# A change to a kernel

A Trainium2 kernel in raw Bass. Each change is traced through the code before it is run; then its result is given, and at the end why.

## The inputs

The reference program's inputs, by name, type and shape:

~~~text
x: float32 [16, 128, 256]
ctx_1024: float32 [16, 128, 256]
mask_Bx1xSxS2_ff0: float32 [16, 1, 128, 128]
L0_xattn_sa_ln_g: float32 [256]
L0_xattn_sa_ln_b: float32 [256]
L0_xattn_sa_in_w: float32 [768, 256]
L0_xattn_sa_in_b: float32 [768]
L0_xattn_sa_out_w: float32 [256, 256]
L0_xattn_sa_out_b: float32 [256]
L0_xattn_ca_q_ln_g: float32 [256]
L0_xattn_ca_q_ln_b: float32 [256]
L0_xattn_ca_kv_ln_g: float32 [256]
L0_xattn_ca_kv_ln_b: float32 [256]
L0_xattn_ca_in_w: float32 [768, 256]
L0_xattn_ca_in_b: float32 [768]
L0_xattn_ca_out_w: float32 [256, 256]
L0_xattn_ca_out_b: float32 [256]
L0_xattn_moe_ln_g: float32 [256]
L0_xattn_moe_ln_b: float32 [256]
L0_xattn_router_w: float32 [8, 256]
L0_xattn_router_b: float32 [8]
L0_xattn_e_fc1_w: float32 [8, 1024, 256]
L0_xattn_e_fc1_b: float32 [8, 1024]
L0_xattn_e_fc2_w: float32 [8, 256, 1024]
L0_xattn_e_fc2_b: float32 [8, 256]
L1_xattn_in_proj_w: float32 [768, 256]
L1_xattn_in_proj_b: float32 [768]
L1_xattn_out_w: float32 [256, 256]
L1_xattn_out_b: float32 [256]
L1_xattn_score_w: float32 [1, 256]
L1_xattn_score_b: float32 [1]
L2_xattn_ln1_w: float32 [256]
L2_xattn_ln2_w: float32 [256]
L2_xattn_Wq: float32 [256, 1024]
L2_xattn_Wk: float32 [256, 256]
L2_xattn_Wv: float32 [256, 256]
L2_xattn_Wo: float32 [1024, 256]
L2_xattn_Wgate: float32 [256, 1024]
L2_xattn_Wup: float32 [256, 1024]
L2_xattn_Wdown: float32 [1024, 256]
L3_xattn_Wq: float32 [256, 256]
L3_xattn_bq: float32 [256]
L3_xattn_Wk: float32 [256, 256]
L3_xattn_bk: float32 [256]
L3_xattn_Wv: float32 [256, 256]
L3_xattn_bv: float32 [256]
L3_xattn_Wo: float32 [256, 256]
L3_xattn_bo: float32 [256]
L3_xattn_ln_gamma: float32 [256]
L3_xattn_ln_beta: float32 [256]
~~~

## The kernel

This version passes the check below. Parts that the changes do not touch are left out, as marked.

~~~python
from contextlib import ExitStack
import numpy as np
import concourse.bass as bass
from concourse import mybir
F32 = mybir.dt.float32
ALU = mybir.AluOpType
ACT = mybir.ActivationFunctionType
AX = mybir.AxisListType.X
P = 128
B = 16
D = 256
C = D // P
GB = 4
G = B // GB
NT = GB * P
H = 16
DH = D // H
E = 8
FF = 1024
FC = FF // P
HD = 64
NKV = 4
HALF = HD // 2
NSTEP = B
# ... lines 25 to 30 stand in the diff
Q_EPS = 1e-5
RMS_EPS = 1e-6
COLS = ["sa_g", "sa_b", "sa_bq", "sa_bk", "sa_bv", "cq_g", "cq_b", "ck_g", "ck_b", "ca_bq", "ca_bk", "ca_bv",
# ... lines 34 to 41 left out
def build(nc, A, out):
    with ExitStack() as ctx:
        def sb(name, shape, dt=F32):
            return ctx.enter_context(nc.sbuf_tensor(name, shape, dt))
        def sem(name):
            return ctx.enter_context(nc.semaphore(name))
# ... lines 48 to 53 left out
        cols = sb("cols", [P, 2 * len(COLS)])
        rows = sb("rows", [P, len(ROWS), D])
        fc1b = sb("fc1b", [P, E * FC])
        rw = sb("rw", [P, C, E])
# ... lines 58 to 64 stand in the diff
        ranks = shape_c[:, 8 + P:8 + P + R]
# ... lines 66 to 75 stand in the diff
        ones_half = sb("ones_half", [P, 2, 2 * DH])
        route = sb("route", [P, 2 * D])
        out_bias = route[:, :].rearrange("p (k d) -> p k d", k=2)
        qk_bias = sb("qk_bias", [P, 4, 2, C])
# ... lines 80 to 85 left out
        rden = sb("rden", [P, 2, H])
        small = sb("small", [P, 64])
        pick_gate = sb("pick_gate", [P, 2, B])
        pick_row = sb("pick_row", [P, 2, B], mybir.dt.int32)
# ... lines 90 to 97 stand in the diff
            n = int(np.prod(shape))
            assert at + n <= W, (at, n)
            v = reg[:, at:at + n]
            if len(shape) == 1:
                return v
            names = "abcdefgh"[:len(shape)]
            return v.rearrange(f"p ({' '.join(names)}) -> p {' '.join(names)}",
                               **{k: s for k, s in zip(names[:-1], shape)})
        xn = view(0, [GB, D])
# ... lines 107 to 121 left out
        hT_a = view(18432, [C, NT])
        cT_a = view(19456, [C, NT])
# ... lines 124 to 137 left out
        xb = view(20480, [2, D])
        xbT = view(20992, [2, C, P])
        yb = view(21504, [2, D])
        h1 = w_ca[:, :, :].rearrange("p c n -> p (c n)").rearrange("p (k f n) -> p k f n", k=2, f=FC)
        picked = view(6144, [2, GB, D])
        l2w = 22016
        wq2 = view(l2w, [C, FF])
        wkv2 = view(l2w + 2048, [C, 2 * D])
        wo2 = view(l2w + 3072, [FC, D])
        wg2 = view(l2w + 5120, [C, FF])
        wu2 = view(l2w + 7168, [C, FF])
        wd2 = view(l2w + 9216, [FC, D])
        down_bias = view(l2w, [E * D])
        routed = view(l2w + 2048, [B, D])
# ... lines 152 to 159 left out
        scores4 = ctx.enter_context(nc.psum_tensor("scores4", [P, 4, 512], F32))
        banks = [scores4[:, i, :] for i in range(4)]
        banks += [ctx.enter_context(nc.psum_tensor(f"bank{i}", [P, 512], F32)) for i in range(4, 8)]
# ... lines 163 to 174 stand in the diff
                 "row_full", "row_ok", "bv_ok", "bias_ok", "pad_ok", "hx_ok", "hc_ok", "q_full0", "q_full1", "q_free0", "q_free1", "chain", "pchain", "const", "stats", "rstd_ok", "xn_ok",
                 "cn_ok", "summed", "divided", "scaled", "values_ok", "scored", "masked", "shifted", "maxed", "probs", "turned", "pt_ok", "biased",
                 "multiplied", "roped", "act_ok", "fc1_full", "fc1_free", "fc2_full", "y_ok",
                 "turned_in", "xb_ok", "routed", "picked_in", "taken", "measured", "keys_ok",
# ... lines 179 to 185 stand in the diff
        q_full = [M["q_full0"], M["q_full1"]]
        q_free = [M["q_free0"], M["q_free1"]]
# ... lines 188 to 209 left out
        def chained(eng, s):
            n = [0]
            def link(ins):
                n[0] += 1
# ... lines 214 to 225 stand in the diff
                    .then_inc(ld_x[g], 16)
                if g == 0:
                    sp.dma_start(w_sa[:], A["w_sa"].rearrange("(c p) n -> p c n", p=P)).then_inc(ld["sa"], 16)
        def small_loads(act):
            for t, n in ((cols, "cols"), (shape_c, "shape_c"), (rows, "rows"), (fc1b, "fc1b"), (rb, "rb"), (sbias, "sbias"),
                         (rope, "rope")):
                act.dma_start(t[:], A[n]).then_inc(ld["small"], 16)
            act.dma_start(rw[:], A["rw"].rearrange("(c p) e -> p c e", p=P)).then_inc(ld["small"], 16)
        def make_constants(pool):
            nc.gpsimd.memset(ident[:], 0.0).then_inc(M["const"], 1)
            nc.gpsimd.memset(ones[:], 1.0).then_inc(M["const"], 1)
            nc.gpsimd.memset(nhalf[:], -0.5).then_inc(M["const"], 1)
            pool.wait_ge(M["const"], 3)
            nc.gpsimd.affine_select(out=ident[:], in_=ident[:], compare_op=ALU.not_equal, fill=1.0, base=0,
                                    pattern=[[-1, P]], channel_multiplier=1).then_inc(M["const"], 1)
            nc.gpsimd.memset(ones_half[:, 0, 0:DH], 0.0).then_inc(M["const"], 1)
# ... lines 242 to 260 stand in the diff
            link(last)
            for j in batches:
# ... lines 263 to 401 left out
        def attention(stages, store=False, router=None):
            N, NG = B * len(stages), G * len(stages)
            AHEAD = 11
            FIRST, LAST = -AHEAD, N + 2
            def stage_of(g):
                return stages[g // G]
# ... lines 408 to 411 left out
            def group_at(t):
                return (t + 5) // 4, (t + 5) % 4
            def pair_out(t):
                return (t - 3) // 2 if 3 <= t < N + 3 and t % 2 == 1 else None
            def routed(step, t):
# ... lines 417 to 419 left out
            def has_results(t):
                return routed("logits", t) + routed_sets("count", t)
            END = LAST if router is None else router.set_slots["place"][-1] + 1
# ... lines 423 to 434 stand in the diff
                if g < NG and phase == 1 and cross(g):
                    in_a.append(("hc0", g))
                    in_b.append(("hc1", g))
                if g < NG and phase == 1 and not cross(g):
# ... lines 439 to 465 left out
            def await_moved(eng, name):
                h = home_of[name]
                eng.wait_ge(M[h + "_free"], homes[h].at[name] + 1)
# ... lines 469 to 478 left out
            def last_in_a(t):
                g, phase = group_at(t)
                return sum(1 for _, gg in in_a if gg < g) + (1 + phase if g < NG else 0)
            def batch(b):
# ... lines 483 to 489 stand in the diff
                def _(pe):
                    def turn(name, g, src, ok, n_ok):
                        bank = claim_home(pe, (name, g))
                        c = int(name[2])
                        if ok is not None:
                            pe.wait_ge(ok, n_ok)
                        for j in range(GB):
                            ins = nc.tensor.transpose(bank[:, j * P:(j + 1) * P], src(g, j)[:, c * P:(c + 1) * P], ident[:])
                        ins.then_inc(full((name, g)), 1)
                    def project(name, g, w0, src):
                        bank = claim_home(pe, (name, g))
                        w = stage_of(g)["w"]
                        for c in range(C):
                            ins = nc.tensor.matmul(bank[:, :], w[:, c, w0:w0 + P], src[:, c, :], start=(c == 0), stop=(c == C - 1))
                        ins.then_inc(full((name, g)), 1)
                    def values(name, g):
                        bank = claim_home(pe, (name, g))
                        w = stage_of(g)["w"]
                        for jj in range(2):
                            j = 2 * int(name[1]) + jj
                            for c in range(C):
                                ins = nc.tensor.matmul(bank[:, jj * D:(jj + 1) * D], keys_from(g)[:, c, j * P:(j + 1) * P],
                                                       w[:, c, 2 * D:3 * D], start=(c == 0), stop=(c == C - 1))
                        ins.then_inc(full((name, g)), 1)
# ... lines 514 to 552 left out
                    def x_rows(g, j):
# ... lines 554 to 556 left out
                    def turn_ctx(name, g):
                        if stage_of(g)["kv"] == "norm":
                            turn(name, g, ctx_rows, M["hc_ok"], sum(GB for gg in range(g + 1) if stage_of(gg)["kv"] == "norm"))
                        else:
                            turn(name, g, ctx_rows, None, 0)
                    def value_bias(k, bank, done):
                        for n in stages[k]["loads"]:
                            pe.wait_ge(ld[n], 16)
                        pe.wait_ge(M["bv_ok"], C * (k + 1))
                        for c in range(C):
# ... lines 567 to 596 stand in the diff
                                    await_moved(pe, (n, (t + 1) // GB))
                            if t >= 1:
                                pe.wait_ge(M["p_ok"], t)
                            scores(t + 1)
                        if g < NG:
# ... lines 602 to 607 left out
                            if phase == 2:
                                if cross(g):
                                    await_moved(pe, ("hc0", g))
                                    await_moved(pe, ("hc1", g))
# ... lines 612 to 614 left out
                            if phase == 1 and not cross(g):
                                await_moved(pe, ("hx0", g))
                                await_moved(pe, ("hx1", g))
                                project("q1", g, P, hT_a)
                        if 0 <= t - 1 < N:
                            pe.wait_ge(M["p_ok"], t)
                            if t - 1 == 0:
                                pe.wait_ge(M["row_ok"], 1)
                                pe.wait_ge(M["pad_ok"], 1)
                            if t - 1 >= 1:
                                pe.wait_ge(M["o_ok"], t - 1)
                            if (t - 1) % GB == 0:
                                await_moved(pe, ("v0", (t - 1) // GB))
                                await_moved(pe, ("v1", (t - 1) // GB))
# ... lines 629 to 640 left out
                        if has_results(t):
                            bank = claim_home(pe, ("re", t))
                            for q in routed("logits", t):
                                await_moved(pe, ("rx", q))
# ... lines 645 to 664 left out
                        if g < NG and phase == 1:
                            await_moved(pe, ("hx0", g))
                            await_moved(pe, ("hx1", g))
# ... lines 668 to 672 left out
                    if router is not None:
                        router.totals(pe, claim_home(pe, ("rt", 0))).then_inc(full(("rt", 0)), 1)
                @block.scalar
                def _(act):
                    def normed(name, g):
                        bank = await_job(act, (name, g))
                        c = int(name[2])
                        q_norm, kv = stage_of(g)["q_norm"], stage_of(g)["kv"]
# ... lines 681 to 696 left out
                    def queries(name, g):
                        by_parity(name, g, Qs, head_rows, qk_bias[:, 2 * (g // G), :, :])
                    def keys(name, g):
                        by_parity(name, g, Ks, head_scale, qk_bias[:, 2 * (g // G) + 1, :, :])
                    def padded_values(name, g):
                        bank = await_job(act, (name, g))
                        v = int(name[1])
                        pairs = VP[:, g % 2, 2 * v:2 * v + 2, :, :].rearrange("p j h d -> p (j h d)")\
                            .rearrange("p (n s d) -> p n s d", s=4, d=DH)[:, :, 0:4:3, :]
                        nc.scalar.activation(pairs, bank[:, :].rearrange("p (n s d) -> p n s d", s=2, d=DH), ACT.Copy)\
                            .then_inc(free((name, g)), 1)
                    if first_program:
# ... lines 709 to 730 stand in the diff
                            if phase == 1 and cross(g):
                                normed("hc1", g)
                            if phase == 2 and cross(g):
                                queries("q1", g)
                            if phase == 3:
                                if g < 2:
                                    act.wait_ge(M["pad_ok"], g + 1)
                                padded_values("v0", g)
                            if phase == 1:
# ... lines 740 to 746 stand in the diff
                            if phase == 1 and cross(g):
                                normed("hc0", g)
                            if phase == 1 and not cross(g):
# ... lines 750 to 765 left out
                def _(pool):
                    link = chained(pool, M["pchain"])
                    n_stats = 0
                    if first_program:
                        make_constants(pool)
                        pool.wait_ge(M["const"], N_CONST)
                    for g in range(NG):
# ... lines 773 to 775 left out
                        for k in range(norms):
                            link(nc.gpsimd.tensor_scalar(ve[:, k, :], mv[:, k, :, 1], LN_EPS, 1.0, ALU.add, ALU.mult))
                            link(nc.gpsimd.tensor_tensor(rstd[:, k, :], ve[:, k, :], nhalf[:], ALU.pow))
                            if k == 0 and g > 0:
# ... lines 780 to 787 stand in the diff
                            for j in range(GB):
                                src, dst, ok = ((xres, xn_a, M["hx_ok"]), (ctxr, cn_a, M["hc_ok"]))[k]
                                nc.gpsimd.tensor_scalar(dst[:, j, :], src[:, (g % G) * GB + j, :], mv[:, k, j, 0:1],
                                                        rstd[:, k, j:j + 1], ALU.subtract, ALU.mult).then_inc(ok, 1)
                        if g % G == 0:
                            pool.wait_ge(M["row_ok"], g // G + 1)
                        for j in range(GB):
                            x = xres[:, (g % G) * GB + j, :]
                            pool.wait_ge(M["hx_ok"], GB * g + j + 1)
                            nc.gpsimd.tensor_tensor(x, x, out_bias[:, g // G, :], ALU.add).then_inc(M["biased"], 1)
                    for t in range(END):
                        for q in routed("stats", t):
                            router.centre(pool, link, q)
# ... lines 801 to 807 stand in the diff
                    def row_stats(n):
                        g, j = n // GB, n % GB
                        b = n % B
                        norms = 2 if stage_of(g)["kv"] == "norm" else 1
                        if g > 0 and j == 0:
                            dve.wait_ge(M["hx_ok"], GB * g)
                            if norms == 2 and stage_of(g - 1)["kv"] == "norm":
                                dve.wait_ge(M["hc_ok"], GB * (g % G))
                        if n < B and j == 0:
                            dve.wait_ge(ld_x[g], 16)
                        if n >= B:
                            await_moved(dve, ("y", (n - B) // 2))
                        ins = nc.vector.bn_stats(st[:, 0, j, :], xres[:, b, :])
                        if norms == 2:
                            dve.wait_ge(ld["ctx"], 16)
# ... lines 823 to 827 left out
                    for t in range(FIRST, END + 1):
# ... lines 829 to 875 left out
                        if t == FIRST + GB - 1:
                            if first_program:
                                dve.wait_ge(ld["small"], 16 * 8)
                                dve.wait_ge(M["const"], N_CONST)
                            for k, stage in enumerate(stages):
# ... lines 881 to 883 left out
                                q0, k0 = COLS.index(stage["bq"]) * 2, COLS.index(stage["bk"]) * 2
                                for s in range(2):
                                    nc.vector.tensor_scalar(qk_bias[:, 2 * k, s, :], cols[:, q0:q0 + C], head_rows[:, s:s + 1], None,
                                                            ALU.mult)
                                    nc.vector.tensor_scalar(qk_bias[:, 2 * k + 1, s, :], cols[:, k0:k0 + C], head_scale[:, s:s + 1],
                                                            spare_row[:, s:s + 1], ALU.mult, ALU.add).then_inc(M["bias_ok"], 1)
                            dve.wait_ge(M["rstd_ok"], 1)
                            for j in range(GB):
                                nc.vector.tensor_scalar(xn_a[:, j, :], xres[:, j, :], mv[:, 0, j, 0:1], rstd[:, 0, j:j + 1],
                                                        ALU.subtract, ALU.mult).then_inc(M["hx_ok"], 1)
# ... lines 894 to 899 stand in the diff
                        for q in routed("stats", t):
                            await_moved(dve, ("y", B // 2 + q))
                            router.stats(dve, link, q)
                        for k in routed_sets("place", t):
                            await_moved(dve, ("re", router.set_slots["count"][k]))
                            router.places(dve, link, k)
                        for k in routed_sets("rank", t):
                            await_moved(dve, ("re", t))
# ... lines 908 to 913 left out
                @block.sync
                def _(sp):
# ... lines 916 to 921 stand in the diff
                        for p in range(B // 2):
                            await_moved(sp, ("y", p))
# ... lines 924 to 926 left out
        def load_up(sp, j):
            e = sp.value_load(block_expert[0:1, j:j + 1], min_val=0, max_val=E - 1)
            sp.dma_start(up_w8[j % 2], A["fc1"][bass.ds(e * D, D), :].rearrange("(c p) f -> p c f", p=P)).then_inc(up_in[j % 2], 16)
# ... lines 930 to 941 stand in the diff
                "turn": [23, 24, 25, 27, 29, 31, 33, 35],
                "logits": [26, 26, 28, 28, 32, 32, 34, 36],
# ... lines 944 to 951 left out
            def stats(self, dve, link, q):
                if q > 0:
                    dve.wait_ge(M["rows_ok"], 2 * q)
# ... lines 955 to 959 left out
                ins.then_inc(M["row_stats"], 1)
            def centre(self, pool, link, q):
                pool.wait_ge(M["row_stats"], q + 1)
                link(nc.gpsimd.tensor_scalar(ve_r, mv_r[:, :, 1], LN_EPS, 1.0, ALU.add, ALU.mult))
                link(nc.gpsimd.tensor_tensor(rstd_r, ve_r, nhalf[:, 0:2], ALU.pow))
                for j in range(2):
                    nc.gpsimd.tensor_scalar(routed[:, 2 * q + j, :], xres[:, 2 * q + j, :], mv_r[:, j, 0:1], rstd_r[:, j:j + 1],
                                            ALU.subtract, ALU.mult).then_inc(M["rows_ok"], 1)
            def turn_rows(self, pe, bank, q):
                pe.wait_ge(M["rows_ok"], 2 * q + 2)
# ... lines 970 to 1005 left out
            def choose(self, dve, link, k):
# ... lines 1007 to 1016 left out
                ins.then_inc(M["chosen_ok"], 1)
                dve.wait_ge(M["chosen_ok"], k + 1)
            def count(self, pe, bank, k):
                b0, n = self.sets[k]
                pe.wait_ge(M["chosen_ok"], k + 1)
# ... lines 1022 to 1030 left out
            def places(self, dve, link, k):
# ... lines 1032 to 1040 left out
                ins.then_inc(M["rows_at"], 1)
                dve.wait_ge(M["rows_at"], k + 1)
# ... lines 1043 to 1054 stand in the diff
                link(nc.vector.tensor_copy(n_rows, bank[:, 0:E]))
                link(nc.vector.tensor_tensor(over, n_rows.unsqueeze(2).to_broadcast([P, E, NSTEP]),
                                             steps.unsqueeze(1).to_broadcast([P, E, NSTEP]), ALU.is_gt))
# ... lines 1058 to 1064 left out
                nc.vector.tensor_scalar(block_expert[:, :], block_at, E - 1.0, None, ALU.min).then_inc(M["tables"], 1)
# ... lines 1066 to 1070 left out
                nc.vector.tensor_scalar(block_row[:, :], finished, float(P), None, ALU.mult).then_inc(M["tables"], 1)
            def first_loads(self, sp):
                sp.wait_ge(M["tables"], 1)
                for j in range(2):
                    load_up(sp, j)
# ... lines 1076 to 1083 stand in the diff
                dve.wait_ge(M["exp_ok"], 1)
                link(nc.vector.tensor_tensor(gl1, gl1, chosen, ALU.mult))
                link(nc.vector.tensor_reduce(total, gl1, AX, ALU.add))
                link(nc.vector.reciprocal(inverse, total))
                nc.vector.tensor_tensor(gates, gl1, inverse.unsqueeze(2).to_broadcast([P, B, E]), ALU.mult).then_inc(M["gates_ok"], 1)
# ... lines 1089 to 1097 left out
        over = view(12336, [E, NSTEP])
# ... lines 1099 to 1113 left out
        def ternary_weight(dve, link, k):
            W = w_l3[:, :, k * D:(k + 1) * D]
            link(nc.vector.tensor_scalar(up_w, W, half_step[:, k:k + 1], gamma[:, k:k + 1], ALU.is_gt, ALU.mult))
            link(nc.vector.tensor_scalar(down_w, W, minus[:, k:k + 1], gamma[:, k:k + 1], ALU.is_lt, ALU.mult))
# ... lines 1118 to 1142 stand in the diff
                    pe.wait_ge(rows_in[j % 2], 16 * (j // 2 + 1))
                    if j >= 2:
# ... lines 1145 to 1147 left out
                    ins.then_inc(M["turned_in"], 1)
# ... lines 1149 to 1159 left out
                def down(j):
                    pe.wait_ge(down_in[j % 2], 16 * (j // 2 + 1))
                    pe.wait_ge(M["fc1_free"], FC * (j + 1))
                    if j >= 2:
                        pe.wait_ge(M["y_ok"], j - 1)
# ... lines 1165 to 1168 left out
                    ins.then_inc(M["fc2_full"], 1)
# ... lines 1170 to 1183 left out
            def _(act):
                def block_rows(j):
                    act.wait_ge(M["turned_in"], j + 1)
# ... lines 1187 to 1201 left out
            def _(dve):
# ... lines 1203 to 1226 left out
        picked = view(14336, [2, GB, 2, D])
# ... lines 1228 to 1274 left out
        def mine(j):
            return slice(j * R, (j + 1) * R)
        def keys_of(j):
            return slice(j * P, (j + 1) * P)
# ... lines 1279 to 1298 stand in the diff
                        nc.gpsimd.tensor_scalar(w[:, c, :], w[:, c, :], col(gain, c), None, ALU.mult)
            @block.tensor
            def _(pe):
                def turn_ctx(c, g):
                    n = (f"hc{c}", g)
                    bank = tok_claim(pe, n)
                    for j in range(GB):
                        ins = nc.tensor.transpose(bank[:, keys_of(j)], ctxr[:, g * GB + j, c * P:(c + 1) * P], ident[:])
                    ins.then_inc(tok_done(n), 1)
                def keys(m, g):
                    n = (f"k{m}", g)
                    bank = tok_claim(pe, n)
                    tok_await_moved(pe, ("hc0", g))
                    tok_await_moved(pe, ("hc1", g))
                    for c in range(C):
                        ins = nc.tensor.matmul(bank[:, :], w_l1[:, c, D + m * P:D + (m + 1) * P], tok_cT[:, c, :],
                                               start=(c == 0), stop=(c == C - 1))
                    ins.then_inc(tok_done(n), 1)
                def values(v, g):
                    n = (f"v{v}", g)
                    bank = tok_claim(pe, n)
                    for jj in range(2):
                        for c in range(C):
                            ins = nc.tensor.matmul(bank[:, jj * D:(jj + 1) * D], tok_cT[:, c, keys_of(2 * v + jj)],
                                                   w_l1[:, c, 2 * D:3 * D], start=(c == 0), stop=(c == C - 1))
                    ins.then_inc(tok_done(n), 1)
# ... lines 1325 to 1339 left out
                def queries(g):
                    bank = tok_claim(pe, ("q", g))
                    tok_await_moved(pe, ("xg", g))
                    for m in range(C):
                        for c in range(C):
                            ins = nc.tensor.matmul(bank[:, m * P:(m + 1) * P], w_l1[:, c, m * P:(m + 1) * P],
                                                   chosen_T[:, g % 2, c * P:(c + 1) * P], start=(c == 0), stop=(c == C - 1))
                    ins.then_inc(tok_done(("q", g)), 1)
                def scores(g):
                    tok_await_moved(pe, ("q", g))
                    tok_await_moved(pe, ("k0", g))
# ... lines 1351 to 1458 left out
            def _(act):
# ... lines 1460 to 1464 left out
                def keys(m, g):
                    bank = tok_await(act, (f"k{m}", g))
                    if g == 3:
                        act.wait_ge(M["st_full"], 1)
                    for s in range(2):
                        ins = nc.scalar.activation(tok_K[:, g % 3, s, m, :], bank[:, :], ACT.Identity,
                                                   scale=head_scale[:, s:s + 1], bias=qk_bias[:, 1, s, m:m + 1])
                    ins.then_inc(tok_moved((f"k{m}", g)), 1)
                def values(v, g):
                    bank = tok_await(act, (f"v{v}", g))
                    if g == 0:
                        act.wait_ge(M["pad_ok"], 1)
                    if g == 3:
                        act.wait_ge(M["nd_full"], 1)
                    pairs = tok_V[:, g % 3, 2 * v:2 * v + 2, :, :].rearrange("p j h d -> p (j h d)")\
                        .rearrange("p (n s d) -> p n s d", s=4, d=DH)[:, :, 0:4:3, :]
                    nc.scalar.activation(pairs, bank[:, :].rearrange("p (n s d) -> p n s d", s=2, d=DH), ACT.Copy)\
                        .then_inc(tok_moved((f"v{v}", g)), 1)
# ... lines 1483 to 1487 left out
                def queries(g):
                    bank = tok_await(act, ("q", g))
                    if g >= 2:
                        act.wait_ge(M["st_full"], g - 1)
                    for s in range(2):
                        for m in range(C):
                            ins = nc.scalar.activation(tok_Q[:, g % 2, s, m, :], bank[:, m * P:(m + 1) * P], ACT.Identity,
                                                       scale=head_rows[:, s:s + 1], bias=qk_bias[:, 0, s, m:m + 1])
                    ins.then_inc(tok_moved(("q", g)), 1)
# ... lines 1497 to 1535 left out
            @block.vector
            def _(dve):
                link = chained(dve, M["chain"])
# ... lines 1539 to 1545 stand in the diff
                                                           in1=x, op0=ALU.mult, op1=ALU.add).then_inc(M["taken"], 1)
                            dve.wait_ge(M["taken"], 2 * b + k + 1)
# ... lines 1548 to 1616 left out
                q0, k0 = COLS.index("l1_bq") * 2, COLS.index("l1_bk") * 2
# ... lines 1618 to 1696 left out
        with nc.Block(no_gpsimd_drain=True) as block:
            @block.tensor
            def _(pe):
# ... lines 1700 to 1714 left out
                def turn(b, i):
                    n = 4 * b + i
                    pe.wait_ge(M["scaled"], n + 1)
                    if n >= 1:
                        pe.wait_ge(M["pt_ok"], n)
                    for s in range(4):
                        ins = nc.tensor.transpose(banks[4][:, s * P:(s + 1) * P], bank_of(n)[0][:, s, :], ident[:])
                    ins.then_inc(M["turned"], 1)
# ... lines 1723 to 1738 left out
                def project(name, b, w, w0s, src):
                    bank = job_claim(pe, name, b)
                    for k, w0 in enumerate(w0s):
                        for c in range(C):
                            ins = nc.tensor.matmul(bank[:, k * P:(k + 1) * P], w[:, c, w0:w0 + P], src[:, c, :],
                                                   start=(c == 0), stop=(c == C - 1))
                    return ins
                def queries(name, b, half):
                    await_job_moved(pe, "at", b)
                    project(name, b, wq2, [(2 * a + half) * P for a in range(A4)], normed_inT[:, b % 2, 0:C, :])\
                        .then_inc(job_done(name, b), 1)
# ... lines 1750 to 1812 left out
            def _(act):
# ... lines 1814 to 1828 left out
                def values(b):
                    bank = await_done(act, "kv", b)
                    if b >= 2:
                        await_done(act, "pv1", b - 2)
                    nc.scalar.activation(values2[:, b % 2, :, :], bank[:, D:2 * D].rearrange("p (h d) -> p h d", d=HD), ACT.Copy)\
                        .then_inc(M["values_ok"], 1)
# ... lines 1835 to 1886 left out
            def _(pool):
# ... lines 1888 to 1933 left out
            def _(dve):
# ... lines 1935 to 1995 left out
                    nc.vector.tensor_tensor(k_sin, bank, sin[1], ALU.mult).then_inc(job_moved("kv", b), 1)
# ... lines 1997 to 2040 left out
        with nc.Block(no_gpsimd_drain=True) as block:
            @block.sync
            def _(sp):
                sp.wait_ge(stored, 16 * (B // 2))
def shape_tables():
# ... lines 2046 to 2052 left out
    before = p[None, :] < p[:, None]
    ranks = np.broadcast_to(np.where(np.arange(R) < TOPK, np.arange(R), -1)[None], (P, R))
    e = np.arange(E)
    ebefore = np.broadcast_to((e[None, :] < e[:, None]).reshape(1, E * E), (P, E * E))
    steps = np.broadcast_to(np.arange(NSTEP)[None] * P, (P, NSTEP))
    expert_rows = np.broadcast_to(np.arange(E)[None] * EROWS, (P, E))
# ... lines 2059 to 2066 stand in the diff
        return v.reshape(C, P).T
    def thirds(name, v):
        return [v[k * D:(k + 1) * D] for k in range(3)]
# ... lines 2070 to 2114 left out
~~~

## The check

Each version is built for the chip and then run in the instruction-level simulator with its race detector on. The run must end, and the outputs must be finite and agree with the reference within bounds. A version can fail by a data race, a semaphore race, a deadlock, NaN or inf, wrong values, a read of memory that it has not written, or a refusal by the build. The simulator fills memory that was never written with NaN and refuses most reads of bytes that still belong to an earlier tile.

## Change 1, to the kernel above

~~~diff
--- before.py
+++ after.py
@@ -25,6 +25,9 @@
 NBLK = (2 * B * P + E * (P - 1)) // P
 EROWS = B * P
 SROWS = E * EROWS + (NBLK - 2 * B) * P
+ID_ROWS = 15
+ID_PARTS = SROWS // P // ID_ROWS
+YROWS = 2 * B * P + P
 TOPK = 10
 R = 32
 LN_EPS = 1e-5
@@ -58,7 +61,7 @@
         rb = sb("rb", [P, E])
         sbias = sb("sbias", [P, 1])
         rope = sb("rope", [P, 2, P])
-        shape_c = sb("shape_c", [P, 8 + P + R + E * E + NSTEP + NBLK + E + 6])
+        shape_c = sb("shape_c", [P, 8 + P + R + E * E + NSTEP + NBLK + E + 6 + 4 * B + 2])
         of_four = shape_c[:, 0:4]
         of_key_head = shape_c[:, 4:8]
         before = shape_c[:, 8:8 + P]
@@ -66,10 +69,13 @@
         ebefore = shape_c[:, 8 + P + R:8 + P + R + E * E].rearrange("p (e f) -> p e f", e=E)
         steps = shape_c[:, 8 + P + R + E * E:8 + P + R + E * E + NSTEP]
         block_ids = shape_c[:, 8 + P + R + E * E + NSTEP:8 + P + R + E * E + NSTEP + NBLK]
-        expert_rows = shape_c[:, -6 - E:-6]
-        head_rows = shape_c[:, -6:-4]
-        head_scale = shape_c[:, -4:-2]
-        spare_row = shape_c[:, -2:]
+        own_ids = shape_c[:, -4 * B - 2:-2].rearrange("p (b s k) -> p b s k", b=B, s=2)
+        no_ids = shape_c[:, -2:]
+        by_shape = shape_c[:, 0:-4 * B - 2]
+        expert_rows = by_shape[:, -6 - E:-6]
+        head_rows = by_shape[:, -6:-4]
+        head_scale = by_shape[:, -4:-2]
+        spare_row = by_shape[:, -2:]
         ident = sb("ident", [P, P])
         ones = sb("ones", [P, P])
         nhalf = sb("nhalf", [P, GB])
@@ -90,8 +96,12 @@
         pick_now = sb("pick_now", [P, 2, GB], mybir.dt.int32)
         block_expert = sb("block_expert", [P, NBLK], mybir.dt.int32)
         block_row = sb("block_row", [P, NBLK], mybir.dt.int32)
-        xs_dram = nc.dram_tensor("expert_rows", (SROWS, D), F32, kind="Internal").ap()
-        ys_dram = xs_dram
+        block_ids_of = sb("block_ids_of", [P, NBLK, 2], mybir.dt.int32)
+        token_ids = sb("token_ids", [P, B, 2, 2], mybir.dt.int32)
+        padding_ids = sb("padding_ids", [P, ID_ROWS, 2], mybir.dt.int32)
+        id_dram = nc.dram_tensor("sorted_ids", (SROWS, 2), mybir.dt.int32, kind="Internal").ap()
+        xn_dram = nc.dram_tensor("routed_rows", (B * P, D), F32, kind="Internal").ap()
+        ys_dram = nc.dram_tensor("expert_out", (YROWS, D), F32, kind="Internal").ap()
         W = 33280
         reg = sb("reg", [P, W])
         def view(at, shape):
@@ -163,12 +173,13 @@
         S = banks[0:4]
         T = banks[4:6]
         Q = banks[6:8]
-        ld = {n: sem("ld_" + n) for n in ("x", "ctx", "small", "sa", "ca", "l1", "l3", "l2", "zeros", "mask", "fc2b")}
+        ld = {n: sem("ld_" + n) for n in ("x", "ctx", "small", "sa", "ca", "l1", "l3", "l2", "ids", "xn", "mask", "fc2b")}
         stored = sem("stored")
         ld_x = [sem(f"ld_x{g}") for g in range(B // GB)]
         ld_pick = [sem(f"ld_pick{b}") for b in range(B)]
         up_in = [sem("up_in0"), sem("up_in1")]
         rows_in = [sem("rows_in0"), sem("rows_in1")]
+        ids_in = [sem(f"ids_in{k}") for k in range(4)]
         y_stored = [sem("y_stored0"), sem("y_stored1")]
         down_in = [sem("down_in0"), sem("down_in1")]
         names = ["s_full", "st_full", "mt_full", "nd_full", "a_full", "b_full", "c_full", "a_free", "b_free", "c_free", "max_ok", "sub_ok", "p_ok", "o_ok",
@@ -179,7 +190,7 @@
                  "counted", "scattered", "xs_ok", "colb_ok", "gat_ok", "exp_ok", "gates_ok",
                  "s0_full", "s1_full", "s2_full", "s3_full", "s0_free", "s1_free", "s2_free", "s3_free",
                  "stats_mid", "rstd_mid", "mid_ok",
-                 "row_stats", "rows_ok", "chosen_ok", "rows_at", "totals", "tables", "put_full"]
+                 "row_stats", "rows_ok", "chosen_ok", "rows_at", "totals", "ids_ok", "tables", "put_full"]
         M = {n: sem(n) for n in names}
         turn_sems = range(M[names[0]].num, M[names[-1]].num + 1)
         assert len(turn_sems) == len(names)
@@ -214,12 +225,7 @@
                 ins.then_inc(s, 1)
                 eng.wait_ge(s, n[0])
             return link
-        ZEROS = 36
-        ZN = SROWS * D // P // ZEROS
-        assert ZN * ZEROS * P == SROWS * D
-        assert ZN <= GB * D
-        zeros = view(17408, [ZN])
-        N_CONST = 9
+        N_CONST = 8
         def first_rows(sp):
             for g in range(G):
                 sp.dma_start(xres[:, g * GB:(g + 1) * GB, :], A["x"].rearrange("b p d -> p b d")[:, g * GB:(g + 1) * GB, :])\
@@ -242,19 +248,22 @@
             nc.gpsimd.memset(ones_half[:, 0, DH:2 * DH], 1.0).then_inc(M["const"], 1)
             nc.gpsimd.memset(ones_half[:, 1, 0:DH], 1.0).then_inc(M["const"], 1)
             nc.gpsimd.memset(ones_half[:, 1, DH:2 * DH], 0.0).then_inc(M["const"], 1)
-            nc.gpsimd.memset(zeros, 0.0).then_inc(M["const"], 1)
         def load_the_rest(sp):
             sp.dma_start(ctxr[:], A["ctx"].rearrange("b p d -> p b d")).then_inc(ld["ctx"], 16)
             for n, t in (("ca", w_ca), ("l1", w_l1), ("l3", w_l3)):
                 sp.dma_start(t[:], A["w_" + n].rearrange("(c p) n -> p c n", p=P)).then_inc(ld[n], 16)
-            sp.wait_ge(M["const"], N_CONST)
-            for k in range(ZEROS):
-                sp.dma_start(xs_dram.rearrange("(p r) d -> p (r d)", p=P)[:, k * ZN:(k + 1) * ZN], zeros)\
-                    .then_inc(ld["zeros"], 16)
+            sp.wait_ge(M["ids_ok"], 1)
+            for a in range(ID_PARTS):
+                sp.dma_start(id_dram[a * P * ID_ROWS:(a + 1) * P * ID_ROWS, :].rearrange("(p r) d -> p (r d)", p=P),
+                             padding_ids[:, :, :].rearrange("p r d -> p (r d)")).then_inc(ld["ids"], 16)
             sp.dma_start(down_bias, A["fc2b"]).then_inc(ld["fc2b"], 16)
-        def load_grouped(sp):
-            for n, t in (("wq2", wq2), ("wkv2", wkv2), ("wo2", wo2), ("wg2", wg2), ("wu2", wu2), ("wd2", wd2)):
-                sp.dma_start(t, A[n].rearrange("(c p) n -> p c n", p=P)).then_inc(ld["l2"], 16)
+        def load_grouped(sp, n):
+            tile = {"wq2": wq2, "wkv2": wkv2, "wo2": wo2, "wg2": wg2, "wu2": wu2, "wd2": wd2}[n]
+            sp.dma_start(tile, A[n].rearrange("(c p) n -> p c n", p=P)).then_inc(ld["l2"], 16)
+        def store_routed(sp, q):
+            sp.wait_ge(M["rows_ok"], 2 * q + 2)
+            sp.dma_start(xn_dram.rearrange("(b p) d -> p b d", p=P)[:, 2 * q:2 * q + 2, :], routed[:, 2 * q:2 * q + 2, :])\
+                .then_inc(ld["xn"], 16)
         def dve_stats(dve, link, src, g, k, batches=range(GB)):
             for j in batches:
                 last = nc.vector.bn_stats(st[:, k, j, :], at(src, g * GB + j))
@@ -423,12 +432,6 @@
             in_a, in_b, in_c = [], [], []
             for t in range(-5, END):
                 g, phase = group_at(t)
-                if g == 0 and stage_of(0)["kv"] == "raw":
-                    if phase == 0:
-                        in_a += [("hc0", 0), ("k0", 0), ("k1", 0), ("hx0", 0)]
-                        in_b += [("hc1", 0), ("hx1", 0), ("v0", 0), ("q1", 0)]
-                        in_c += [("v1", 0), ("q0", 0)]
-                    continue
                 if g < NG and phase == 0:
                     in_a.append(("hx0", g))
                     in_b.append(("hx1", g))
@@ -483,7 +486,6 @@
                 return slice((b % GB) * P, (b % GB + 1) * P)
             def rows_of(r):
                 return slice(32 * r, 32 * r + 32)
-            raw_first = stage_of(0)["kv"] == "raw"
             first_program = not cross(0)
             with nc.Block(no_gpsimd_drain=True) as block:
                 @block.tensor
@@ -567,30 +569,11 @@
                             ins = nc.tensor.matmul(bank[:, 0:D], bv_cols[k][:, c * P:(c + 1) * P], stages[k]["w"][:, c, 3 * D:4 * D],
                                                    start=(c == 0), stop=(c == C - 1))
                         ins.then_inc(done, 1)
-                    def raw_group():
-                        turn_ctx("hc0", 0)
-                        turn_ctx("hc1", 0)
-                        await_moved(pe, ("hc0", 0))
-                        await_moved(pe, ("hc1", 0))
-                        project("k0", 0, D, cT_a)
-                        project("k1", 0, D + P, cT_a)
-                        turn("hx0", 0, x_rows, M["hx_ok"], GB)
-                        turn("hx1", 0, x_rows, M["hx_ok"], GB)
-                        values("v0", 0)
-                        values("v1", 0)
-                        await_moved(pe, ("hx0", 0))
-                        await_moved(pe, ("hx1", 0))
-                        project("q0", 0, 0, hT_a)
-                        project("q1", 0, P, hT_a)
                     if first_program:
                         pe.wait_ge(M["const"], N_CONST)
-                    if not raw_first:
-                        value_bias(0, banks[4], M["row_full"])
+                    value_bias(0, banks[4], M["row_full"])
                     for t in range(-5, END):
-                        if raw_first and t == -5:
-                            raw_group()
-                            value_bias(0, banks[4], M["row_full"])
-                        g, phase = group_at(t) if t >= -1 or not raw_first else (NG, 0)
+                        g, phase = group_at(t)
                         if 0 <= t + 1 < N:
                             if (t + 1) % GB == 0:
                                 for n in ("q0", "q1", "k0", "k1"):
@@ -709,22 +692,8 @@
                         small_loads(act)
                         act.wait_ge(ld["small"], 16 * 8)
                     act.wait_ge(M["bias_ok"], 2 * len(stages))
-                    def raw_group():
-                        normed("hc0", 0)
-                        normed("hc1", 0)
-                        keys("k0", 0)
-                        keys("k1", 0)
-                        normed("hx0", 0)
-                        normed("hx1", 0)
-                        act.wait_ge(M["pad_ok"], 1)
-                        padded_values("v0", 0)
-                        padded_values("v1", 0)
-                        queries("q0", 0)
-                        queries("q1", 0)
                     for t in range(-5, END):
-                        if raw_first and t == -5:
-                            raw_group()
-                        g, phase = group_at(t - 1) if t >= 0 or not raw_first else (NG, 0)
+                        g, phase = group_at(t - 1)
                         if t > -5 and g < NG:
                             if phase == 0:
                                 normed("hx1", g)
@@ -740,7 +709,7 @@
                                 queries("q0", g)
                             if phase == 3:
                                 padded_values("v1", g)
-                        g, phase = group_at(t) if t >= -1 or not raw_first else (NG, 0)
+                        g, phase = group_at(t)
                         if g < NG:
                             if phase == 0:
                                 normed("hx0", g)
@@ -780,8 +749,6 @@
                                 await_job(pool, ("hx1", g - 1))
                             if k == 1 and stage_of(g - 1)["kv"] == "norm":
                                 await_job(pool, ("hc1", g - 1))
-                            elif k == 1:
-                                pool.wait_ge(ld["zeros"], 16 * ZEROS)
                             if g == 0:
                                 pool.sem_inc(M["rstd_ok"], 1)
                                 continue
@@ -801,7 +768,9 @@
                         for k in routed_sets("place", t):
                             router.scatter(pool, k)
                     if router is not None:
-                        pool.wait_ge(M["scattered"], 16 * 2 * B)
+                        pool.wait_ge(ld["xn"], 16 * B // 2)
+                        gather_rows(pool, 0)
+                        gather_rows(pool, 1)
                 @block.vector
                 def _(dve):
                     link = chained(dve, M["chain"])
@@ -894,6 +863,11 @@
                             nc.vector.memset(mxpad, 0.0)
                             nc.vector.memset(VP[:, 0, :, :, :], 0.0).then_inc(M["pad_ok"], 1)
                             nc.vector.memset(VP[:, 1, :, :, :], 0.0).then_inc(M["pad_ok"], 1)
+                            if first_program:
+                                nc.vector.tensor_copy(padding_ids[:, :, :], no_ids.unsqueeze(1).to_broadcast([P, ID_ROWS, 2]))\
+                                    .then_inc(M["ids_ok"], 1)
+                                nc.vector.tensor_copy(token_ids[:, :, :, :].rearrange("p b s k -> p (b s k)"),
+                                                      own_ids.rearrange("p b s k -> p (b s k)")).then_inc(M["ids_ok"], 1)
                             dve.wait_ge(M["row_full"], 1)
                             nc.vector.tensor_tensor(out_bias[:, 0, :], banks[4][:, 0:D], row(stages[0]["ob"]), ALU.add)\
                                 .then_inc(M["row_ok"], 1)
@@ -916,6 +890,8 @@
                     if first_program:
                         first_rows(sp)
                         load_the_rest(sp)
+                        for q in range(B // 2):
+                            store_routed(sp, q)
                     if router is not None:
                         router.first_loads(sp)
                     if store:
@@ -930,12 +906,19 @@
         def load_down(sp, j):
             e = sp.value_load(block_expert[0:1, j:j + 1], min_val=0, max_val=E - 1)
             sp.dma_start(down_w8[j % 2], A["fc2"][bass.ds(e * FF, FF), :].rearrange("(f p) d -> p f d", p=P)).then_inc(down_in[j % 2], 16)
-        def load_rows(sp, j):
+        def load_ids(sp, j):
             r = sp.value_load(block_row[0:1, j:j + 1], min_val=0, max_val=SROWS - P)
-            sp.dma_start(xb[:, j % 2, :], xs_dram[bass.ds(r, P), :]).then_inc(rows_in[j % 2], 16)
-        def store_rows(sp, j):
-            r = sp.value_load(block_row[0:1, j:j + 1], min_val=0, max_val=SROWS - P)
-            sp.dma_start(ys_dram[bass.ds(r, P), :], yb[:, j % 2, :]).then_inc(y_stored[j % 2], 16)
+            sp.dma_start(block_ids_of[:, j, :], id_dram[bass.ds(r, P), :]).then_inc(ids_in[j % 4], 16)
+        def gather_rows(pool, j):
+            pool.wait_ge(ids_in[j % 4], 16 * (j // 4 + 1))
+            if j >= 2:
+                pool.wait_ge(M["turned_in"], j - 1)
+            nc.gpsimd.indirect_dma_start(xb[:, j % 2, :], None, xn_dram,
+                                         bass.IndirectOffsetOnAxis(block_ids_of[:, j, 0:1], 0)).then_inc(rows_in[j % 2], 16)
+        def scatter_rows(pool, j):
+            pool.wait_ge(M["y_ok"], j + 1)
+            nc.gpsimd.indirect_dma_start(ys_dram, bass.IndirectOffsetOnAxis(block_ids_of[:, j, 1:2], 0),
+                                         yb[:, j % 2, :], None).then_inc(y_stored[j % 2], 16)
         class Router:
             slots = {
                 "stats": [20, 22, 24, 26, 28, 30, 32, 34],
@@ -1043,12 +1026,13 @@
             def scatter(self, pool, k):
                 b0, n = self.sets[k]
                 if k == 0:
-                    pool.wait_ge(ld["zeros"], 16 * ZEROS)
+                    pool.wait_ge(ld["ids"], 16 * ID_PARTS)
+                    pool.wait_ge(M["ids_ok"], 2)
                 pool.wait_ge(M["rows_at"], k + 1)
                 for b in range(b0, b0 + n):
                     for s in range(2):
-                        nc.gpsimd.indirect_dma_start(xs_dram, bass.IndirectOffsetOnAxis(pick_row[:, s, b:b + 1], 0),
-                                                     routed[:, b, :], None).then_inc(M["scattered"], 16)
+                        nc.gpsimd.indirect_dma_start(id_dram, bass.IndirectOffsetOnAxis(pick_row[:, s, b:b + 1], 0),
+                                                     token_ids[:, b, s, :], None).then_inc(M["scattered"], 16)
             def totals(self, pe, bank):
                 return nc.tensor.matmul(bank[:, 0:E], ones[:, :], chosen_before[:, B, :], start=True, stop=True)
             def block_tables(self, dve, link, bank):
@@ -1076,8 +1060,8 @@
                     load_down(sp, j)
                 sp.wait_ge(M["tables"], 2)
                 sp.wait_ge(M["scattered"], 16 * 2 * B)
-                for j in range(2):
-                    load_rows(sp, j)
+                for j in range(4):
+                    load_ids(sp, j)
             def dve_gates(self, dve, link):
                 link(nc.vector.tensor_reduce(top, logit, AX, ALU.max))
                 nc.vector.tensor_tensor(gl1, logit, top.unsqueeze(2).to_broadcast([P, B, E]), ALU.subtract).then_inc(M["shifted"], 1)
@@ -1118,25 +1102,33 @@
             link(nc.vector.tensor_tensor(up_w, up_w, down_w, ALU.subtract))
             link(nc.vector.tensor_tensor(up_w, up_w, W, ALU.subtract))
             link(nc.vector.tensor_tensor(W, W, up_w, ALU.add))
+        grouped_at = {8: "wkv2", 13: "wo2", 18: "wg2", 23: "wu2", 28: "wd2"}
         with nc.Block(no_gpsimd_drain=True) as block:
             @block.sync
             def _(sp):
                 for j in range(NBLK):
                     if j + 2 < NBLK:
                         sp.wait_ge(M["turned_in"], j + 1)
-                        load_rows(sp, j + 2)
+                        if j + 4 < NBLK:
+                            load_ids(sp, j + 4)
                         sp.wait_ge(M["fc1_full"], FC * (j + 1))
                         load_up(sp, j + 2)
-                    if j >= 1:
-                        if j + 1 < NBLK:
-                            sp.wait_ge(M["fc2_full"], j)
-                            load_down(sp, j + 1)
-                        sp.wait_ge(M["y_ok"], j)
-                        store_rows(sp, j - 1)
-                sp.wait_ge(M["y_ok"], NBLK)
-                store_rows(sp, NBLK - 1)
-                sp.wait_ge(y_stored[0], 16 * ((NBLK + 1) // 2))
-                sp.wait_ge(y_stored[1], 16 * (NBLK // 2))
+                    if j >= 1 and j + 1 < NBLK:
+                        sp.wait_ge(M["fc2_full"], j)
+                        load_down(sp, j + 1)
+                    if j in grouped_at:
+                        load_grouped(sp, grouped_at[j])
+            @block.gpsimd
+            def _(pool):
+                for j in range(NBLK):
+                    if j + 2 < NBLK:
+                        gather_rows(pool, j + 2)
+                    if j >= 2:
+                        scatter_rows(pool, j - 2)
+                scatter_rows(pool, NBLK - 2)
+                scatter_rows(pool, NBLK - 1)
+                pool.wait_ge(y_stored[0], 16 * ((NBLK + 1) // 2))
+                pool.wait_ge(y_stored[1], 16 * (NBLK // 2))
             @block.tensor
             def _(pe):
                 def turn_rows(j):
@@ -1279,20 +1271,22 @@
         with nc.Block(no_gpsimd_drain=True) as block:
             @block.sync
             def _(sp):
-                for b in range(GB):
-                    sp.wait_ge(ld_pick[b], 32)
+                def expert_rows_in(g):
+                    if g >= 2:
+                        sp.wait_ge(M["taken"], 2 * GB * (g - 1))
+                    for j in range(GB):
+                        b = g * GB + j
+                        sp.dma_start(picked[:, g % 2, j, :, :].rearrange("p k d -> p (k d)"),
+                                     ys_dram[2 * P * b:2 * P * (b + 1), :].rearrange("(p k) d -> p (k d)", k=2))\
+                            .then_inc(ld_pick[b], 16)
+                expert_rows_in(0)
+                expert_rows_in(1)
                 sp.dma_start(mask2, A["mask"].rearrange("b q k -> q b k")).then_inc(ld["mask"], 16)
-                load_grouped(sp)
+                load_grouped(sp, "wq2")
+                expert_rows_in(2)
+                expert_rows_in(3)
             @block.gpsimd
             def _(pool):
-                for g in range(G):
-                    if g >= 2:
-                        pool.wait_ge(M["taken"], 2 * GB * (g - 1))
-                    for j in range(GB):
-                        for k in range(2):
-                            nc.gpsimd.indirect_dma_start(picked[:, g % 2, j, k, :], None, ys_dram,
-                                                         bass.IndirectOffsetOnAxis(pick_row[:, k, g * GB + j:g * GB + j + 1], 0))\
-                                .then_inc(ld_pick[g * GB + j], 16)
                 pool.wait_ge(ld["l2"], 16 * 6)
                 for w, gain in ((wq2, "ln1"), (wkv2, "ln1"), (wg2, "ln2"), (wu2, "ln2")):
                     for c in range(C):
@@ -1539,7 +1533,7 @@
                 def take(g):
                     for j in range(GB):
                         b = g * GB + j
-                        dve.wait_ge(ld_pick[b], 32)
+                        dve.wait_ge(ld_pick[b], 16)
                         for k in range(2):
                             x = xres[:, b, :]
                             nc.vector.scalar_tensor_tensor(out=x, in0=picked[:, g % 2, j, k, :], scalar=pick_gate[:, k, b:b + 1],
@@ -2059,8 +2053,11 @@
     block_ids = np.broadcast_to(np.arange(NBLK)[None], (P, NBLK))
     head_rows = np.stack([p % 32 >= DH, p % 32 < DH], axis=1)
     spare_row = np.stack([p % 32 == 0, p % 32 == DH], axis=1)
+    tokens = np.arange(B)[None, :] * P + p[:, None]
+    own_ids = np.stack([np.stack([tokens, 2 * tokens + s], axis=-1) for s in range(2)], axis=2).reshape(P, 4 * B)
+    no_ids = np.stack([p, 2 * B * P + p], axis=1)
     table = np.concatenate([of_four * DH ** -0.5, of_key_head, before, ranks, ebefore, steps, block_ids,
-                            expert_rows, head_rows, head_rows * DH ** -0.5, spare_row], axis=1).astype(np.float32)
+                            expert_rows, head_rows, head_rows * DH ** -0.5, spare_row, own_ids, no_ids], axis=1).astype(np.float32)
     return rope, table
 def lay_out(i):
     def chunks(v):
~~~

### Trace

1. Hunks in order.
- Constants: `ID_ROWS` 15, `ID_PARTS`, `YROWS`.
- `shape_c` grows by 66 columns; new views `own_ids`, `no_ids`, `by_shape`.
- New SBUF `block_ids_of`, `token_ids`, `padding_ids`; DRAM `id_dram`, `xn_dram`, separate `ys_dram`.
- Semaphores: `zeros` goes; `ids`, `xn`, `ids_in0..3`, `ids_ok` come.
- `zeros` view and memset removed; `N_CONST` 8.
- `load_the_rest` fills `id_dram`; `load_grouped` takes one name; new `store_routed`.
- Raw-first schedule removed from the job lists, PE and ACT.
- Pool: `zeros` wait removed; the `scattered` wait becomes an `xn` wait plus two gathers.
- DVE: two id copies. SP: `store_routed` loop.
- `load_ids`, `gather_rows`, `scatter_rows` replace `load_rows`, `store_rows`.
- Router scatters ids; `first_loads` loads four id blocks.
- Expert block: SP loads five weight tiles; new Pool program.
- Token block: `picked` comes by plain DMA; `ld_pick` waits 16.
- Host table gains the ids.

2. Counts. NBLK = (4096 + 1016)//128 = 39. SROWS = 16384 + 7·128 = 17280 = 135·128, so ID_PARTS = 9 and 9·128·15 = 17280 rows are all filled. `make_constants` increments `const` 3 + 1 + 4 = 8 times. SP loses its `const` wait with the zero DMAs; the fill now waits `ids_ok` ≥ 1, raised by the `padding_ids` copy. The table ends in 64 + 2 columns, matching `[-66:-2]` and `[-2:]`. The largest id is 4096 + 127 = 4223 < YROWS = 4224, exact in fp32.

3. Is the router in the same program as `load_the_rest`? `store_routed` runs under `first_program` and waits `rows_ok`, raised only by `centre`. The calls of `attention` are left out. The removed branch `elif k == 1` pairs a normed stage with an earlier different stage inside one program, which fits a two-stage first call carrying the router. `down_bias`, loaded in `load_the_rest`, fits too. SP order: stores need `rows_ok` 2..16, all raised by Pool, which needs from SP only DMAs issued before the stores, then `tables`. No cycle on printed lines.

4. Removed wait on Pool: it guarded `cn_a` against the reads of `zeros` at 17408. Those DMAs and the memset are gone, so nothing is left to guard. The raw-first branches are removed alike from lists, PE and ACT; they were active only when stage 0 had `kv == "raw"`. The stage definitions are left out.

5. `ids_ok`. Both copies sit after `dve.wait_ge(ld["small"], 16 * 8)` in the same `t`. Increments come from VectorE's in-order queue: 1 for `padding_ids`, 2 for `token_ids`; the scatter waits 2 and `ld["ids"]` 144, the full count. The copies are fp32 to int32, SBUF to SBUF, the `padding_ids` one with a step-0 middle dimension on the source, the form `to_broadcast` already has on VectorE. Their neighbours write `VP` and `out_bias`, which are disjoint.

6. `id_dram`: fill, then scatter after 144, then `load_ids` after `scattered` ≥ 512. Each scatter has int32 on both sides, 8-byte rows, and the unique `pick_row` indices that the row scatter used. Pool's own `scattered` wait is dropped, yet its gathers wait `ids_in`, which follow SP's wait. `16 * B // 2` = 128 = 8 stores × 16, the full count, so `xn_dram` has landed before gather 0.

7. Can a wait on `ids_in[s]` be met by two DMAs? The Trainium skill, "DMA: Bandwidth & Descriptors", states that two DMAs in flight on one semaphore can fill each other's count. `first_loads` issues blocks 0..3 on slots 0..3. At SP trip j, `load_ids(j + 4)` on slot j%4 follows `turned_in` ≥ j+1. That needs `rows_in` of block j, hence gather j, issued after Pool's wait for `ids_in[j % 4]`. Trip 0: load 4 follows the wait for 16. Trip 20: load 24, slot 0, reaches 112 after the wait for 96. Trip 34: load 38, the last. Each increment follows the previous wait, and each block has its own column of `block_ids_of`.

8. `rows_in` and `xb`. Gather j ≥ 2 waits `turned_in` ≥ j−1, the turn of block j−2 in the same slot, which is the value the old `load_rows(j + 2)` waited on. One DMA per slot is in flight.

9. Pool order. Trip j: gather j+2 needs turn j; scatter j−2 needs `y_ok` ≥ j−1. The VectorE write of `yb` for block j must wait for store j−2; that line is left out, and the per-slot counts (20 and 19 stores) are unchanged. Is there a cycle? Scatter j−2 is issued after gather j+2, which needs turn j and ids j+2 (SP trip j−2, needing turn j−2). Turn j needs gather j from trip j−2. `y_ok` of block j waits on scatter j−2; `down(j + 2)` needs it, and PE must issue turn j before that. Turn j necessarily precedes `down(j)`, so no cycle forms. Trips 37 and 38 scatter 35 and 36; the tail scatters 37 and 38.

10. `ys_dram` writers. A real row goes to 2·token + s, unique over all blocks, and 4096 such rows cover everything the token block reads. A padding row at partition p keeps `no_ids`? The fill uses `(p r)` within each part: row a·1920 + 15p + r receives `[p, 4096 + p]`, where p is the fill partition, not row mod 128. A block of 128 consecutive rows therefore spans about nine fill partitions, and up to 15 padding rows share one destination index.

11. Consequences. Within one scatter the index repeats. The same skill page says indices must be unique within one DMA, and a repeated row keeps one writer's data; these rows are ≥ 4096 and never read, so values hold. Across scatters: scatter j−2 and j−1 use different semaphores, and Pool waits on `y_stored` only at the end. Scatter j waits `y_ok` ≥ j+1, which at best implies store j−2 landed, not store j−1. The page also says nothing orders two DMAs except the completion semaphore. Do adjacent blocks share a padding row? Expert e starts at 2048e. Its last block, around offset 512, has fill partition (row mod 1920)//15; block j+1 is usually the first block of the next expert, full of real rows. So ordinary neighbours do not collide.

12. The tail blocks decide. Used blocks number between 32 and 39; about 4096/128 + 8/2 = 36 is typical, leaving spare blocks. SROWS reserves 7·128 extra rows for them, so they take distinct rows from 16384 on, all padding (the `block_row` lines are left out). Row 16384 lies in part 8 at offset 1024. Spare block 0 covers offsets 1024..1151, fill partitions 68..76. Spare block 1 covers 1152..1279, partitions 76..85, since 76·15 = 1140..1154 straddles the edge. Both write row 4096 + 76. Every edge at 1024 + 128k for k = 1..6 is off a multiple of 15. Two consecutive spare blocks thus write one DRAM row from scatters on opposite slots, unordered: a write-write race, needing two spare blocks.

13. Remaining places. `wkv2` overlays `routed`, read by `store_routed`; the load at trip 8 follows gathers that followed `xn` ≥ 128. `wq2` overlays `down_bias` and stays late. Whether `wo2`..`wd2` overlay anything live in the expert block cannot be formed from printed lines. `ld["l2"]` totals 96. `picked` layout `(p k)` matches 2·(128b + p) + k; slot reuse waits `taken` 8 and 16.

14. Weighing. Counts, semaphores and ordering of real rows close. The padding rows of `ys_dram` do not: repeated indices inside a scatter and a shared row between adjacent spare-block scatters have no ordering line. It depends on the routing leaving spare blocks and on the detector following indirect destinations. The forecast is a data race on `ys_dram`; a pass remains possible since outputs would be right.

Verdict before the run: it fails with a data race (chance of passing: 42 in 100).

### Result

The version failed with a data race.

~~~text
RaceCondition: Single-core race (core 0)
WRITE(expert_out) without proper synchronization with prior op WRITE(expert_out) that updates y_stored1 to 304, but this WRITE only waited on y_stored1 >= 288. Both are SDMA packets (numbered per (queue, engine) ring, over the whole run, in the order their producers registered them): prior is packets on SWDGE queue 0 (qPoolDynamic) engines 13,14,15 (#108 on engine 0); current is packet #109 on SWDGE queue 0 (qPoolDynamic) engine 0: one is a single packet on engine 0 and the other is sprayed over several engines, of which that one is not known to move, alone, the bytes both touch, so no ring po [cut]
Prior Instruction I-6638 :  PL DMACopy out=[dt.float32@expert_out_set:[[256, 4224], [1, 256]]] in=[dt.float32@reg_set+21760:[[33280, 128], [1, 256]], dt.int32@block_ids_of_set+75:[[78, 128], [1, 1]], R[Pool_last_index_6636]] queue=qPoolDynamic mode=Copy oob_is_err=True cce_op=AluOpType.bypass single_packet=False ant_dge_precooked=False  update:S[y_stored1]+=16
Current Instruction I-6642 :  PL DMACopy out=[dt.float32@expert_out_set:[[256, 4224], [1, 256]]] in=[dt.float32@reg_set+21504:[[33280, 128], [1, 256]], dt.int32@block_ids_of_set+77:[[78, 128], [1, 1]], R[Pool_last_index_6640]] queue=qPoolDynamic mode=Copy oob_is_err=True cce_op=AluOpType.bypass single_packet=False ant_dge_precooked=False  update:S[y_stored0]+=16
~~~

## Trying a fix

Step 12 found it: columns 75 and 77 are scatters 37 and 38; 304 is 37's store, 288 only 35's. Scatters need an order under any routing, so each waits for its predecessor. The fill now also ends the repeated indices of steps 10 and 11.

~~~diff
--- before.py
+++ after.py
@@ -255,6 +255,6 @@
             sp.wait_ge(M["ids_ok"], 1)
             for a in range(ID_PARTS):
-                sp.dma_start(id_dram[a * P * ID_ROWS:(a + 1) * P * ID_ROWS, :].rearrange("(p r) d -> p (r d)", p=P),
-                             padding_ids[:, :, :].rearrange("p r d -> p (r d)")).then_inc(ld["ids"], 16)
+                sp.dma_start(id_dram[a * P * ID_ROWS:(a + 1) * P * ID_ROWS, :].rearrange("(r p) d -> p r d", p=P),
+                             padding_ids[:, :, :]).then_inc(ld["ids"], 16)
             sp.dma_start(down_bias, A["fc2b"]).then_inc(ld["fc2b"], 16)
         def load_grouped(sp, n):
@@ -917,4 +917,6 @@
                                          bass.IndirectOffsetOnAxis(block_ids_of[:, j, 0:1], 0)).then_inc(rows_in[j % 2], 16)
         def scatter_rows(pool, j):
+            if j >= 1:
+                pool.wait_ge(y_stored[(j - 1) % 2], 16 * ((j - 1) // 2 + 1))
             pool.wait_ge(M["y_ok"], j + 1)
             nc.gpsimd.indirect_dma_start(ys_dram, bass.IndirectOffsetOnAxis(block_ids_of[:, j, 1:2], 0),
~~~

Scatter 38 waits for 304 on y_stored1, the full count of store 37, so no two scatters overlap. The next increment of that slot follows the wait in Pool order, and the awaited DMA is already issued, so neither a semaphore race nor a deadlock arises. The fill still covers 17280 rows, and 128-row-aligned blocks get distinct padding destinations. The main risk is a second fault in the token block, which the failing run may not have reached. Chance of passing: 76 in 100.

The patched version passed the check.

The run reported no race, and by the code each scatter waits for the full count of its predecessor, so no unordered pair of scatters is left. Only scatters that share a padding row need that order; the wait holds all of them, because the routing is not known when the code is built. The wait cures the fault for the check and gives up the overlap of adjacent stores; gathers issued later by Pool queue behind it. The new fill was not tested alone, and its distinct indices rest on left-out lines behind `block_row` likely giving multiples of 128. No further place to mend shows in the printed code. The patched version was not run on a chip.

## Why change 1 failed

The rule is in the Trainium skill, "DMA: Bandwidth & Descriptors": a write is ordered after an earlier DMA's write by a wait on that DMA's completion semaphore; a shared queue does not do it. Before the change `store_rows` wrote each block back to its own `block_row` range, likely disjoint, so neighbouring stores needed no such wait. By the code a chip's result is unharmed, since `expert_rows_in` reads only rows below 4096.

On a chip. Only the checker objects to this; by the code and the pages no harm to the result on a chip follows (not run).

The trace in hindsight. Steps 10 and 12 decided it, with step 11's point that no wait lies between adjacent scatters. Step 11's sentence that nothing but the completion semaphore orders two DMAs is too wide: within one ring a later packet's write comes after an earlier packet's read. Two writes, as here, have no such order. As for the location, the printed engines fit step 12's edge at 1152 and, likely, row 4096 + 76.

The reported pair bears on step 14's doubts: the detector follows indirect destinations, and two spare blocks likely remained, one fewer than the typical 36 used blocks would leave.

The failing run reported no repeat inside one scatter. The patched version's fill is meant to remove those repeats, but then padding in any two blocks can share rows 4096 + p, so that fill leans on the new wait.

Steps 3, 4, 9 and 12 rested on left-out lines (the `attention` calls, stage definitions, `yb` wait, `block_row`). Step 11's "ordinary neighbours do not collide" was an estimate.

To carry over. When plain stores become indirect scatters with dummy rows for padding, compute from the fill layout which dummy indices two scatters can share, all-padding blocks included. Then check that, of two scatters that can share a row, the later is ordered behind a wait on the completion semaphore of the earlier, or give them separate dummy rows. A wait on the scatter's own slot alone does not cover a scatter issued after the awaited one on another slot.
